# A change to a kernel

A Trainium2 kernel in Tile for eight cores. Each change is traced through the code before it is run; then its result is given, and at the end why.

## The inputs

From the reference program:

~~~python
kernel_name = 'mk_hybrid_d1_jaxref_r8_ecb210'
~~~

The reference program's inputs, by name, type and shape, before any split over the cores:

~~~text
L0_attn_a_x: bfloat16 [4, 1024, 128]
L0_attn_a_Wk: bfloat16 [128, 128]
L0_attn_a_Wq: bfloat16 [128, 128]
L0_attn_a_Wv: bfloat16 [128, 128]
L0_attn_a_Wo: bfloat16 [128, 128]
L0_attn_a_bo: bfloat16 [128]
L0_attn_a_kln_w: bfloat16 [8]
L0_attn_a_kln_b: bfloat16 [8]
L0_attn_a_qln_w: bfloat16 [8]
L0_attn_a_qln_b: bfloat16 [8]
L0_attn_b_ternary_factor_u: bfloat16 [1024, 128]
L0_attn_b_ternary_factor_v: bfloat16 [1024, 128]
L0_ffn_ln1_g: bfloat16 [128]
L0_ffn_ln1_b: bfloat16 [128]
L0_ffn_attn_w: bfloat16 [128, 128]
L0_ffn_ln2_g: bfloat16 [128]
L0_ffn_ln2_b: bfloat16 [128]
L0_ffn_gate_w: bfloat16 [8, 128]
L0_ffn_gate_proj: bfloat16 [8, 512, 128]
L0_ffn_up_proj: bfloat16 [8, 512, 128]
L0_ffn_down_proj: bfloat16 [8, 128, 512]
~~~

## The kernel

This version passes the check below. Parts that the changes do not touch are left out, as marked.

~~~python
from functools import partial as F_
from itertools import chain
import ml_dtypes
import numpy as np
import concourse.tile as tile
from concourse import bass, mybir
from concourse.kernels.custom_comms.operand import DstId, remote_transfer
from concourse.libnrt import (
    PhysicalAddress,
    get_dma_mask_from_physical,
    logical_to_physical_core_id,
)
F32 = mybir.dt.float32
BF = mybir.dt.bfloat16
HF = mybir.dt.float16
AF = mybir.ActivationFunctionType
ALU = mybir.AluOpType
AX = mybir.AxisListType
ET = mybir.EngineType
EPS = 1e-5
GROUPS = [list(range(8))]
SAFE = 75.0
def input_shard_spec():
    return {
        "L0_attn_a_x": (("core_a", "core_b"), None, None),
        "L0_attn_b_ternary_factor_u": ("hbm", None),
        "L0_attn_b_ternary_factor_v": ("hbm", None),
    }
# ... lines 29 to 37 left out
    kk = np.arange(128)[:, None, None]
# ... lines 39 to 46 left out
def kernel(tc, ins, outs):
    nc = tc.nc
    out = outs[0][:]
    W = {k[3:]: v[:] for k, v in ins.items()}
# ... lines 51 to 54 left out
    V, S, G, PE = nc.vector, nc.scalar, nc.gpsimd, nc.tensor
    from contextlib import ExitStack
    with ExitStack() as st:
        con = st.enter_context(tc.tile_pool(name="con", bufs=1))
        psF = st.enter_context(tc.tile_pool(name="psF", bufs=2, space=bass.MemoryType.PSUM))
        psV = st.enter_context(tc.tile_pool(name="psV", bufs=4, space=bass.MemoryType.PSUM))
        sm = st.enter_context(tc.tile_pool(name="sm", bufs=2))
        pd = st.enter_context(tc.tile_pool(name="pd", bufs=2, space=bass.MemoryType.DRAM))
        pstk = ExitStack()
        pf1 = pstk.enter_context(tc.tile_pool(name="pf", bufs=2))
        rst = ExitStack()
        raw = rst.enter_context(tc.tile_pool(name="raw", bufs=1))
        def vps(shape, dt=F32, nm="v"):
            return psV.tile(shape, dt, name=nm, tag="v")
        def fps(nm="f"):
            return psF.tile([128, 2, 512], F32, name=nm, tag="f")
        S.preload_act_table_set("natural_log_exp_and_others")
        xall = raw.tile([128, 8, 128], BF, name="xall")
        nc.sync.dma_start(out=xall[:, 0:4], in_=x[0, 0:512].rearrange("(n p) e -> p n e", p=128))
        nc.scalar.dma_start(out=xall[:, 4:8], in_=x[0, 512:1024].rearrange("(n p) e -> p n e", p=128))
        epst = con.tile([128, 1], F32, name="epst")
        mhalf = con.tile([128, 16], F32, name="mhalf")
        V.memset(epst[:], EPS)
        V.memset(mhalf[:], -0.5)
        LD = nc.sync.dma_start
        ident = con.tile([128, 128], BF, name="ident")
        LD(out=ident[:], in_=nc.inline_tensor(cst["ident"], name="c_ident")[:])
        identh = con.tile([128, 128], HF, name="identh")
        V.tensor_copy(out=identh[:], in_=ident[:])
        wqk = raw.tile([128, 2, 128], BF, name="wqk")
        LD(out=wqk[:, 1], in_=W["attn_a_Wk"])
        LD(out=wqk[:, 0], in_=W["attn_a_Wq"])
        hblk = raw.tile([128, 128], BF, name="hblk")
        LD(out=hblk[:], in_=nc.inline_tensor(cst["hblk"], name="c_hblk")[:])
        wv = raw.tile([128, 128], BF, name="wv")
        LD(out=wv[:], in_=W["attn_a_Wv"])
        hmask = raw.tile([128, 24], BF, name="hmask")
        LD(out=hmask[:], in_=nc.inline_tensor(cst["hmask"], name="c_hmask")[:])
        prm = raw.tile([128, 4, 8], BF, name="prm")
        for i, nm in enumerate(("qln_w", "qln_b", "kln_w", "kln_b")):
            LD(out=prm[:, i], in_=W["attn_a_" + nm].unsqueeze(0).broadcast_to([128, 8]))
        qkp = raw.tile([128, 4], F32, name="qkp")
        causal2 = raw.tile([128, 2, 64], BF, name="causal2")
        LD(out=causal2[:], in_=nc.inline_tensor(cst["causal"], name="c_causal")[:].rearrange("o p f -> p o f"))
        causal = raw.tile([128, 2, 32], BF, name="causal")
        V.tensor_copy(
            out=causal[:].rearrange("p b q -> p (b q)"),
            in_=causal2[:, bass.ds(par, 1)].rearrange("p o f -> p (o f)"),
        )
        aw = raw.tile([128, 128], BF, name="aw")
        LD(out=aw[:], in_=W["ffn_attn_w"])
        gw = raw.tile([8, 128], BF, name="gw")
        LD(out=gw[:], in_=W["ffn_gate_w"])
        wgn = raw.tile([128, 32, 128], BF, name="wgn")
        wun = raw.tile([128, 32, 128], BF, name="wun")
        wdn = raw.tile([128, 8, 512], BF, name="wdn")
        lnp = con.tile([128, 4], BF, name="lnp")
        wo = raw.tile([128, 128], BF, name="wo")
        bo = raw.tile([128, 128], BF, name="bo")
        id32t = con.tile([128, 128], F32, name="id32t")
        xq = raw.tile([128, 2, 2, 128], BF, name="xq")
        xqv = x[0].rearrange("(m q p b) e -> p q m b e", m=2, q=128, p=2, b=2)
        for hf in range(2):
# ... lines 118 to 122 left out
            if hf == 0:
# ... lines 124 to 128 left out
                LD(
                    out=xq[:].rearrange("q m b e -> q m (b e)"),
                    in_=xqv[bass.ds(par, 1)].rearrange("o q m b e -> (o q) m (b e)"),
                )
        fu, fv = W["attn_b_ternary_factor_u"], W["attn_b_ternary_factor_v"]
        fun = con.tile([128, 4, 128], BF, name="fun")
        fvn = con.tile([128, 4, 128], BF, name="fvn")
        LD(out=fun[:], in_=fu.rearrange("(n p) e -> p n e", p=128))
        LD(out=fvn[:], in_=fv.rearrange("(n p) e -> p n e", p=128))
        lnp32 = con.tile([128, 4], F32, name="lnp32")
        xo = con.tile([128, 2, 2, 256], HF, name="xo")
        xr = [con.tile([128, 256], HF, name=f"xr{m}") for m in range(2)]
        gr = [con.tile([128, 256], HF, name=f"gr{m}") for m in range(2)]
        gs = [con.tile([128, 256], HF, name=f"gs{m}") for m in range(2)]
        orv = [con.tile([128, 8, 256], BF, name=f"orv{m}") for m in range(2)]
        omine = [con.tile([128, 256], BF, name=f"omine{m}") for m in range(2)]
        wgT = con.tile([128, 32, 128], HF, name="wgT")
        wuT = con.tile([128, 32, 128], HF, name="wuT")
        wdT = con.tile([128, 32, 128], HF, name="wdT")
        awT = con.tile([128, 128], HF, name="awT")
        gwT = con.tile([128, 8], F32, name="gwT")
        fuT = con.tile([128, 4, 128], HF, name="fuT")
        fvT = con.tile([128, 4, 128], HF, name="fvT")
        def prep_small():
            tp = vps([128, 1024], BF)
            PE.transpose(tp[:, 0:128], aw[:], ident[:])
            PE.transpose(tp[:, 128:136], gw[:], ident[0:8, 0:8])
            V.tensor_copy(out=awT[:], in_=tp[:, 0:128])
            V.tensor_copy(out=gwT[:], in_=tp[:, 128:136])
            V.tensor_copy(out=lnp32[:], in_=lnp[:])
            yield
        def prep_weights(lo, hi):
            wdnv = wdn[:].rearrange("h e (c i) -> h (e c) i", c=4)
            for o in range(lo, hi):
                for src, dst in ((wgn, wgT), (wun, wuT), (wdnv, wdT)):
                    tp = vps([128, 8, 128], BF)
                    for i in range(8):
                        PE.transpose(tp[:, i], src[:, 8 * o + i], ident[:])
                        if i == 3:
                            yield
                    V.tensor_copy(out=dst[:, 8 * o : 8 * o + 8], in_=tp[:])
                    yield
        def prep_b():
            tp = vps([128, 8, 128], BF)
            for i in range(4):
                PE.transpose(tp[:, i], fun[:, i], ident[:])
                PE.transpose(tp[:, 4 + i], fvn[:, i], ident[:])
                if i == 1:
                    yield
            V.tensor_copy(out=fuT[:], in_=tp[:, 0:4])
            V.tensor_copy(out=fvT[:], in_=tp[:, 4:8])
            yield
        def bn(xt, nb, nm):
            s6 = sm.tile([128, nb, 6], F32, name="s6" + nm)
            mv = sm.tile([128, nb, 2], F32, name="mv" + nm)
            for i in range(nb):
                V.bn_stats(out=s6[:, i], in_=xt[:, i])
            for i in range(nb):
                V.bn_aggr(out=mv[:, i], in_=s6[:, i])
            return mv
        x1 = con.tile([128, 4, 128], F32, name="x1")
        x2 = con.tile([128, 4, 128], F32, name="x2")
        A = {}
        SC = float(1.0 / np.sqrt(8.0))
        def attn_setup(pa):
            wm = sm.tile([128, 32], F32, name="wm")
            V.tensor_reduce(
                out=wm[:], in_=wqk[:].rearrange("p a (h s) -> p (a h) s", s=8), axis=AX.X, op=ALU.add
            )
            A["wqkc"] = pa.tile([128, 2, 128], HF, name="wqkc")
            V.scalar_tensor_tensor(
                out=A["wqkc"][:].rearrange("p a (h s) -> p (a h) s", s=8),
                in0=wm[:].unsqueeze(2).broadcast_to([128, 32, 8]), scalar=-0.125,
                in1=wqk[:].rearrange("p a (h s) -> p (a h) s", s=8), op0=ALU.mult, op1=ALU.add,
            )
            pm = sm.tile([128, 4, 8], F32, name="pm")
            V.tensor_tensor(
                out=pm[:], in0=prm[:], in1=hmask[:, 16:24].unsqueeze(1).broadcast_to([128, 4, 8]), op=ALU.mult
            )
            V.tensor_reduce(out=qkp[:], in_=pm[:], axis=AX.X, op=ALU.add)
            A["wqm"] = sm.tile([128, 2, 16], F32, name="wqm")
            for a in range(2):
                V.tensor_tensor(
                    out=A["wqm"][:, a], in0=hmask[:, 0:16], in1=qkp[:, a : a + 1].broadcast_to([128, 16]), op=ALU.mult
                )
            A["kT"] = pa.tile([128, 1024], HF, name="kT")
            A["qm"] = pa.tile([128, 16, 2, 256], HF, name="qm")
            A["va"] = pa.tile([128, 8, 16, 9], BF, name="va")
            V.memset(A["va"][:, :, :, 8:9], 1.0)
            A["xb"] = pa.tile([128, 4, 128], F32, name="xb")
        def guard(pa):
            s2 = sm.tile([128, 4, 8], F32, name="g_s2")
            V.tensor_tensor(out=s2[:], in0=prm[:], in1=prm[:], op=ALU.mult)
            t = sm.tile([128, 4], F32, name="g_t")
            V.tensor_reduce(out=t[:, 0:2], in_=s2[:, 0:4:2], axis=AX.X, op=ALU.max)
            V.tensor_reduce(out=t[:, 2:4], in_=s2[:, 1:4:2], axis=AX.X, op=ALU.add)
            V.scalar_tensor_tensor(
                out=t[:, 0:2], in0=t[:, 0:2], scalar=8.0, in1=t[:, 2:4], op0=ALU.mult, op1=ALU.add
            )
            V.tensor_tensor(out=t[:, 2:3], in0=t[:, 0:1], in1=t[:, 1:2], op=ALU.mult)
            V.tensor_scalar(out=t[:, 3:4], in0=t[:, 2:3], scalar1=SAFE * SAFE * 2.0, scalar2=None, op0=ALU.is_le)
            A["flag"] = pa.tile([128, 1], mybir.dt.int32, name="flag")
            V.tensor_scalar(out=A["flag"][:], in0=t[:, 3:4], scalar1=0.0, scalar2=None, op0=ALU.is_equal)
            A["os"] = pa.tile([128, 4, 128], HF, name="os")
            G.memset(A["os"][:], 0.0)
        def attn_true_max(pa):
            kT, qm, va = A["kT"], A["qm"], A["va"]
            mk = pa.tile([128, 2, 512], BF, name="mk_n")
            nc.sync.dma_start(
                out=mk[:].rearrange("p b k -> p (b k)"),
                in_=nc.inline_tensor(cst["cneg"], name="c_cneg")[:][bass.ds(par, 1)].rearrange("o p f -> p (o f)"),
            )
            ss = pa.tile([128, 1024], F32, name="ss")
            Ps = pa.tile([128, 1024], BF, name="Ps")
            PT = pa.tile([128, 8, 128], BF, name="PT")
            mx = pa.tile([128, 2], F32, name="mx")
            for m in range(2):
                nk = 512 * (m + 1)
                for b in range(2):
                    with tc.For_i(0, 16) as h:
                        sp = [vps([128, 512], F32, "sp") for _ in range(m + 1)]
                        for a in range(m + 1):
                            PE.matmul(
                                sp[a][:], lhsT=qm[:, bass.ds(h, 1), m, 128 * b : 128 * b + 128].rearrange("p o q -> p (o q)"),
                                rhs=kT[:, 512 * a : 512 * a + 512], start=True, stop=True,
                            )
                        V.tensor_tensor(out=ss[:, 512 * m : nk], in0=sp[m][:], in1=mk[:, b], op=ALU.add)
                        if m:
                            V.tensor_copy(out=ss[:, 0:512], in_=sp[0][:])
                        V.tensor_reduce(out=mx[:, 0:1], in_=ss[:, 0:nk], axis=AX.X, op=ALU.max)
                        V.tensor_scalar(out=mx[:, 0:1], in0=mx[:, 0:1], scalar1=-SC, scalar2=None, op0=ALU.mult)
                        S.activation(Ps[:, 0:nk], ss[:, 0:nk], AF.Exp, scale=SC, bias=mx[:, 0:1])
                        tp = vps([128, 8, 128], BF)
                        for kb in range(nk // 128):
                            PE.transpose(tp[:, kb], Ps[:, 128 * kb : 128 * kb + 128], ident[:])
                        V.tensor_copy(out=PT[:, 0 : nk // 128], in_=tp[:, 0 : nk // 128])
                        av = vps([128, 9])
                        for kb in range(nk // 128):
                            PE.matmul(
                                av[:], lhsT=PT[:, kb], rhs=va[:, kb, bass.ds(h, 1)].rearrange("p o s -> p (o s)"),
                                start=(kb == 0), stop=(kb == nk // 128 - 1),
                            )
                        V.reciprocal(out=mx[:, 1:2], in_=av[:, 8:9])
                        V.tensor_scalar(
                            out=A["os"][:, 2 * m + b, bass.ds(h * 8, 8)], in0=av[:, 0:8], scalar1=mx[:, 1:2], scalar2=None, op0=ALU.mult
                        )
            V.memset(A["wqm"][:], 0.0)
        def attn_pro(pa, m):
            xm = xall[:, 4 * m : 4 * m + 4]
            mv = bn(xm, 4, "0")
            rs = sm.tile([128, 4], F32, name="rs0")
            S.activation(rs[:], mv[:, :, 1], AF.Ln, bias=epst[:])
            S.activation(rs[:], rs[:], AF.Exp, scale=-0.5)
            if m == 0:
                attn_setup(pa)
            yield
            xn = pa.tile([128, 4, 128], HF, name=f"xn{m}")
            tp = vps([128, 4, 128], HF)
            for i in range(4):
                V.tensor_scalar(
                    out=xn[:, i], in0=xm[:, i], scalar1=mv[:, i, 0:1], scalar2=rs[:, i : i + 1],
                    op0=ALU.subtract, op1=ALU.mult,
                )
                PE.transpose(tp[:, i], xn[:, i], identh[:])
            xnT = pa.tile([128, 512], HF, name=f"xnT{m}")
            V.tensor_copy(out=xnT[:], in_=tp[:].rearrange("p n e -> p (n e)"))
            yield
            kq = fps("kq")
            kqf = kq[:].rearrange("p a b -> p (a b)")[:, 0:768]
            PE.matmul(kq[:, 0], lhsT=A["wqkc"][:, 1], rhs=xnT[:], start=True, stop=True)
            PE.matmul(
                kq[:, 1, 0:256].rearrange("e (b q) -> e b q", b=2), lhsT=A["wqkc"][:, 0],
                rhs=xnT[:].rearrange("e (q p b) -> e p b q", q=128, p=2, b=2)[:, bass.ds(par, 1)].rearrange(
                    "e o b q -> e (o b) q"
                ),
                start=True, stop=True,
            )
            sq = pa.tile([128, 768], HF, name=f"sq{m}")
            S.activation(sq[:], kqf, AF.Square, scale=0.25)
            yield
            lv = pa.tile([128, 768], F32, name=f"lv{m}")
            for lo, hi in ((0, 512), (512, 768)):
                vp = vps([128, hi - lo], F32, "vp")
                PE.matmul(vp[:], lhsT=hblk[:], rhs=sq[:, lo:hi], start=True, stop=True)
                S.activation(lv[:, lo:hi], vp[:], AF.Ln, bias=epst[:])
            S.activation(lv[:], lv[:], AF.Exp, scale=-0.5)
            yield
            A["fin", m] = (kqf, lv, xnT)
            yield
        def attn_fin(pa, m):
            kqf, lv, xnT = A["fin", m]
            z = pa.tile([128, 768], HF, name=f"z{m}")
            V.tensor_tensor(out=z[:], in0=kqf, in1=lv[:], op=ALU.mult)
            V.tensor_scalar(
                out=A["kT"][:, 512 * m : 512 * m + 512], in0=z[:, 0:512], scalar1=qkp[:, 2:3], scalar2=qkp[:, 3:4],
                op0=ALU.mult, op1=ALU.add,
            )
            for j in range(16):
                (G if j >= 10 else V).tensor_scalar(
                    out=A["qm"][:, j, m], in0=z[:, 512:768], scalar1=A["wqm"][:, 0, j : j + 1],
                    scalar2=A["wqm"][:, 1, j : j + 1], op0=ALU.mult, op1=ALU.add,
                )
            vv = vps([128, 4, 128])
            for i in range(4):
                PE.matmul(vv[:, i], lhsT=xnT[:, 128 * i : 128 * i + 128], rhs=wv[:], start=True, stop=True)
            V.tensor_copy(
                out=A["va"][:, 4 * m : 4 * m + 4, :, 0:8], in_=vv[:].rearrange("p n (h s) -> p n h s", s=8)
            )
        def resid():
            for m in range(2):
                G.tensor_tensor(
                    out=A["xb"][:, 2 * m : 2 * m + 2], in0=xq[:, m],
                    in1=bo[:].unsqueeze(1).broadcast_to([128, 2, 128]), op=ALU.add,
                )
            yield
        def attn_scores(pp, fill):
            kT, qm, va = A["kT"], A["qm"], A["va"]
            avs = []
            todo = []
            started = set()
            def do_av(m, kb, Pv, c):
                av = A["av", m]
                for h in range(4 * c, 4 * c + 4):
                    for b in range(2):
                        PE.matmul(
                            av[:, b, h, 0:9], lhsT=Pv[:, h, b], rhs=va[:, kb, h], start=m not in started,
                            stop=(kb == 4 * m + 3), skip_group_check=True,
                        )
                        started.add(m)
            slot = 0
            for m in range(2):
                A["av", m] = vps([128, 2, 16, 16], F32, "av")
                for kb in range(4 * m + 4):
                    kd = kb - 4 * m
                    qlo = 32 * kd if kd > 0 else 0
                    n = 128 - qlo
                    P = pp.tile([128, 32, 128], BF, name="P")
                    if qlo:
                        G.memzero(P[:, :, 0:qlo])
                    nh = 4 if kd <= 1 else 8
                    for hp in range(16 // nh):
                        sc = fps("sc")
                        w = nh * n
                        for a in range(2):
                            for hh in range(nh // 2):
                                h = nh * hp + a * (nh // 2) + hh
                                PE.matmul(
                                    sc[:, a, hh * 2 * n : (hh + 1) * 2 * n].rearrange("p (b q) -> p b q", b=2),
                                    lhsT=kT[:, 128 * kb : 128 * kb + 128],
                                    rhs=qm[:, h, m].rearrange("p (b q) -> p b q", b=2)[:, :, qlo:128],
                                    start=True, stop=True, skip_group_check=True,
                                )
                        S.activation(
                            P[:, 2 * nh * hp : 2 * nh * (hp + 1), qlo:128].rearrange("p (a c) q -> p a c q", a=2),
                            sc[:, :, 0:w].rearrange("p a (c q) -> p a c q", q=n),
                            AF.Exp, scale=SC,
                        )
                        slot += 1
                        for _ in range(nh // 4):
                            if todo and todo[0][0] <= slot - 2:
                                todo.pop(0)[1]()
                        fill(m, kb, hp)
                    if kd >= 0:
                        reg = P[:].rearrange("p (h b) q -> p h b q", b=2)[:, :, :, qlo : qlo + 32]
                        V.tensor_tensor(
                            out=reg, in0=reg, in1=causal[:].unsqueeze(1).broadcast_to([128, 16, 2, 32]), op=ALU.mult
                        )
                    Pv = P[:].rearrange("p (h b) q -> p h b q", b=2)
                    todo += [(slot, F_(do_av, m, kb, Pv, c)) for c in range(4)]
            for _, f in todo:
                f()
        def attn_tail(m):
            av = A["av", m]
            rc = sm.tile([128, 2, 16], F32, name="rc")
            V.reciprocal(out=rc[:], in_=av[:, :, :, 8])
            o = sm.tile([128, 2, 128], HF, name="o")
            V.tensor_tensor(
                out=o[:].rearrange("p b (h s) -> p b h s", s=8), in0=av[:, :, :, 0:8],
                in1=rc[:].unsqueeze(3).broadcast_to([128, 2, 16, 8]), op=ALU.mult,
            )
            V.copy_predicated(
                out=o[:].rearrange("p b e -> p (b e)"), mask=A["flag"][:].broadcast_to([128, 256]),
                data=A["os"][:, 2 * m : 2 * m + 2].rearrange("p b e -> p (b e)"),
            )
            yield
            tp = vps([128, 2, 128], HF)
            for b in range(2):
                PE.transpose(tp[:, b], o[:, b], identh[:])
            oT = sm.tile([128, 2, 128], HF, name="oT")
            V.tensor_copy(out=oT[:], in_=tp[:])
            yield
            po = vps([128, 2, 128])
            for b in range(2):
                PE.matmul(po[:, b], lhsT=oT[:, b], rhs=wo[:], start=True, stop=True)
            V.tensor_tensor(
                out=x1[:, 2 * m : 2 * m + 2], in0=po[:], in1=A["xb"][:, 2 * m : 2 * m + 2], op=ALU.add
            )
            yield
        def rstd(out_, in_, n, act_rs):
            if act_rs:
                S.activation(out_, in_, AF.Ln)
                S.activation(out_, out_, AF.Exp, scale=-0.5)
            else:
                with tc.high_priority():
                    G.tensor_tensor(out=out_, in0=in_, in1=mhalf[:, 0:n], op=ALU.pow)
        def ffn_pro(pf, xt, R, use_exp=False, act_rs=False):
            mv = bn(xt, 2, "f")
            vv = sm.tile([128, 2, 2], F32, name="vv")
            V.tensor_scalar(out=vv[:, 0], in0=mv[:, :, 1], scalar1=EPS, scalar2=None, op0=ALU.add)
            V.tensor_scalar(
                out=vv[:, 1], in0=mv[:, :, 1], scalar1=1.0 + EPS, scalar2=EPS * EPS, op0=ALU.mult, op1=ALU.add
            )
            rr = sm.tile([128, 2, 2], F32, name="rr")
# ... lines 442 to 444 left out
            y = pf.tile([128, 2, 128], F32, name="y")
            l1 = pf.tile([128, 2, 128], HF, name="l1")
            for i in range(2):
                V.tensor_scalar(
                    out=l1[:, i], in0=xt[:, i], scalar1=mv[:, i, 0:1], scalar2=rr[:, 1, i : i + 1],
                    op0=ALU.subtract, op1=ALU.mult,
                )
            yield
            tp = vps([128, 2, 128], HF)
            for i in range(2):
                PE.transpose(tp[:, i], l1[:, i], identh[:])
            for i in range(2):
                G.tensor_scalar(
                    out=y[:, i], in0=xt[:, i], scalar1=mv[:, i, 0:1], scalar2=rr[:, 0, i : i + 1],
                    op0=ALU.subtract, op1=ALU.mult,
                )
            l1T = pf.tile([128, 2, 128], HF, name="l1T")
            S.activation(l1T[:], tp[:], AF.Identity, bias=lnp32[:, 1:2], scale=lnp32[:, 0:1])
            yield
            yield
            hp = vps([128, 2, 128])
            for i in range(2):
                PE.matmul(hp[:, i], lhsT=l1T[:, i], rhs=awT[:], start=True, stop=True)
            h = pf.tile([128, 2, 128], F32, name="h")
            V.tensor_tensor(out=h[:], in0=hp[:], in1=y[:], op=ALU.add)
            R["acc"] = pf.tile([128, 2, 128], F32, name="acc")
            G.tensor_tensor(out=R["acc"][:], in0=h[:], in1=xt, op=ALU.add)
            mv2 = bn(h, 2, "g")
            r2 = sm.tile([128, 2], F32, name="r2")
            V.tensor_scalar(out=r2[:], in0=mv2[:, :, 1], scalar1=EPS, scalar2=None, op0=ALU.add)
            rstd(r2[:], r2[:], 2, act_rs)
            for _ in range(3):
                yield
            t0 = pf.tile([128, 2, 128], F32, name="t0")
            for i in range(2):
                V.tensor_scalar(
                    out=t0[:, i], in0=h[:, i], scalar1=mv2[:, i, 0:1], scalar2=r2[:, i : i + 1],
                    op0=ALU.subtract, op1=ALU.mult,
                )
            yield
            tq = vps([128, 2, 128])
            for i in range(2):
                PE.transpose(tq[:, i], t0[:, i], id32t[:])
            tT = R["tT"] = pf.tile([128, 256], HF, name="tT")
            tT32 = pf.tile([128, 256], F32, name="tT32")
            V.tensor_scalar(
                out=tT32[:], in0=tq[:].rearrange("p n e -> p (n e)"), scalar1=lnp[:, 2:3], scalar2=lnp[:, 3:4],
                op0=ALU.mult, op1=ALU.add,
            )
            S.activation(
                tT[:], tq[:].rearrange("p n e -> p (n e)"), AF.Identity, bias=lnp32[:, 3:4], scale=lnp32[:, 2:3]
            )
            yield
            yield
            lp = vps([128, 2, 8])
            for i in range(2):
                PE.matmul(lp[:, i], lhsT=tT32[:, 128 * i : 128 * i + 128], rhs=gwT[:], start=True, stop=True)
            lg = sm.tile([128, 2, 8], F32, name="lg")
            V.tensor_copy(out=lg[:], in_=lp[:])
            top = sm.tile([128, 2, 8], F32, name="top")
            for i in range(2):
                V.max(out=top[:, i], in_=lg[:, i])
            s12 = sm.tile([128, 2, 1], F32, name="s12")
            V.tensor_tensor(out=s12[:], in0=top[:, :, 0:1], in1=top[:, :, 1:2], op=ALU.add)
            cw = R["cw"] = sm.tile([128, 2, 8], F32, name="cw")
            V.scalar_tensor_tensor(
                out=cw[:], in0=lg[:], scalar=2.0, in1=s12[:].broadcast_to([128, 2, 8]), op0=ALU.mult, op1=ALU.subtract
            )
            mk = sm.tile([128, 2, 8], F32, name="mk")
            V.tensor_tensor(out=mk[:], in0=lg[:], in1=top[:, :, 1:2].broadcast_to([128, 2, 8]), op=ALU.is_ge)
            if use_exp:
                S.activation(cw[:], cw[:], AF.Exp, scale=-1.0)
                V.tensor_scalar(out=cw[:], in0=cw[:], scalar1=1.0, scalar2=None, op0=ALU.add)
                V.reciprocal(out=cw[:], in_=cw[:])
            else:
                S.activation(cw[:], cw[:], AF.Tanh, scale=0.5)
                V.tensor_scalar(out=cw[:], in0=cw[:], scalar1=0.5, scalar2=0.5, op0=ALU.mult, op1=ALU.add)
            V.tensor_tensor(out=cw[:], in0=cw[:], in1=mk[:], op=ALU.mult)
            yield
        def ffn_both(pf, R, xouts, need, done):
            items = [(m, e) for m in range(2) for e in range(8)]
            st_g, st_a = {}, {}
            def gate(m, e):
                if e == 0:
                    need(m)
                gp = fps("g")
                gv = gp[:].rearrange("p a f -> p (a f)").rearrange("p (c n) -> p c n", n=256)
                for c in range(4):
                    PE.matmul(gv[:, c], lhsT=wgT[:, 4 * e + c], rhs=R[m]["tT"][:], start=True, stop=True)
                sg = st_g[m, e] = pf.tile([128, 4, 256], HF, name="sg", bufs=3)
                S.activation(sg[:], gv, AF.Silu)
            def up_(m, e):
                act = st_a[m, e] = pf.tile([128, 4, 256], HF, name="act", bufs=3)
                for c0 in (0, 2):
                    up = vps([128, 2, 256])
                    for c in range(2):
                        PE.matmul(up[:, c], lhsT=wuT[:, 4 * e + c0 + c], rhs=R[m]["tT"][:], start=True, stop=True)
                    V.tensor_tensor(out=act[:, c0 : c0 + 2], in0=up[:], in1=st_g[m, e][:, c0 : c0 + 2], op=ALU.mult)
            def down(m, e):
                act, cw, acc = st_a[m, e], R[m]["cw"], R[m]["acc"]
# ... lines 545 to 559 left out
                else:
                    oe = pf.tile([128, 2, 128], F32, name="oe", bufs=3)
# ... lines 562 to 577 left out
        def mix(main, *others):
            for _ in main:
                for o in others:
                    next(o, None)
            for o in others:
                for _ in o:
                    pass
        def spread(g, n):
            for _ in g:
                for _ in range(n):
                    yield
        def wait_(n, g):
            for _ in range(n):
                yield
            yield from g
        def mix2(main, *others):
            for _ in main:
                for o in others:
                    next(o, None)
        def run(g):
            for _ in g:
                pass
        def b_pro(cc, xt, m):
            xm = xt[:, 2 * m : 2 * m + 2]
            mv = bn(xm, 2, "b")
            rb = sm.tile([128, 2], F32, name="rb")
# ... lines 604 to 607 left out
            xn = sm.tile([128, 2, 128], HF, name="xnb")
# ... lines 609 to 620 left out
        Gsb = con.tile([128, 8, 128], F32, name="Gsb")
        def attn_b(pb, pb2, pq, cc, xt):
            xf = xo[:].rearrange("p m a f -> p (m a f)")
            live = {}
            def prep_a(cp, nm, lo, hi):
                if lo == 0:
                    live[nm, cp] = pb2.tile([128, 1024], HF, name=nm)
                wt = fuT if nm == "uT" else fvT
                ps = vps([128, hi - lo])
                PE.matmul(ps[:], lhsT=wt[:, cp], rhs=xf[:, lo:hi], start=True, stop=True)
                dst = live[nm, cp][:, lo:hi]
                if nm == "vT":
                    S.copy(dst, ps[:])
                else:
                    V.tensor_copy(out=dst, in_=ps[:])
            def prep_v(cp):
                vT = live["vT", cp]
                v1 = pb.tile([128, 8, 128], HF, name="v1")
# ... lines 639 to 644 left out
                vr = pb2.tile([128, 4, 8, 128], HF, name="vr")
                live["vr", cp] = vr
                vd = pd.tile([128, 1024], HF, name="vd")
# ... lines 648 to 653 left out
            def prep_u(cp):
                uT = live["uT", cp]
                ut = pb2.tile([128, 8, 128], HF, name="ut")
                live["ut", cp] = ut
                tp = vps([128, 8, 128], HF)
                for i in range(8):
                    PE.transpose(tp[:, i], uT[:, 128 * i : 128 * i + 128], identh[:])
                V.tensor_copy(out=ut[:], in_=tp[:])
            def f_mm(cp, sb, th):
                if ("qt", cp) not in live:
                    live["qt", cp] = pb2.tile([128, 2, 8, 2, 512], HF, name="qt")
                qh = live["qh", cp, sb, th] = pq.tile([128, 2, 512], HF, name="qh")
# ... lines 666 to 674 left out
            def f_tr(cp, sb, th):
                V.transpose(
                    out=live["qt", cp][:, th, sb].rearrange("p c f -> p (c f)").bitcast(F32),
                    in_=live["qh", cp, sb, th][:].rearrange("p c f -> p (c f)").bitcast(F32),
                )
            def v2_step(cp, th, s0, s1):
# ... lines 681 to 691 left out
                if ("v2s", cp) not in live:
                    live["v2s", cp] = pb2.tile([128, 2, 512], HF, name="v2s")
# ... lines 694 to 696 left out
            def v1_step(cp, q):
                if q == 0:
                    live["v1p", cp] = [vps([128, 256], F32, f"v1p{g}") for g in range(4)]
                v1p, vr = live["v1p", cp], live["vr", cp]
                qtv = live["qt", cp][:].rearrange("p h s c (J k t) -> p c h J t s k", J=8, t=2)
                for Jr in range(2 * q, 2 * q + 2):
                    J = Jr
                    JB, Jq = J // 4, J % 4
                    for t in range(2):
                        for ci in range(2):
                            for g in range(4):
                                PE.matmul(
                                    v1p[g][64 * ci : 64 * ci + 64].rearrange("p (s k) -> p s k", k=32),
                                    lhsT=vr[32 * g : 32 * g + 32, Jq, 2 * JB + t, 64 * ci : 64 * ci + 64],
                                    rhs=qtv[32 * g : 32 * g + 32, ci, J // 8, J % 8, t],
                                    start=(Jr == 0 and t == 0), stop=(Jr == 15 and t == 1), skip_group_check=True,
                                )
                if q == 7:
                    v1s = pb.tile([128, 8, 4, 32], HF, name="v1s")
                    live["v1s", cp] = v1s
                    for g in range(4):
                        dst = v1s[:, :, g]
                        src = v1p[g][:].rearrange("p (s k) -> p s k", k=32)
                        V.tensor_scalar(out=dst, in0=src, scalar1=2.0**-10, scalar2=None, op0=ALU.mult)
            OWN, PEER = (0, 1, 4, 5), (2, 3, 6, 7)
            def proj(cp, blocks, dst, add=None):
                v1s, v2s = live["v1s", cp], live["v2s", cp]
                nb_ = len(blocks)
                gp = vps([128, nb_, 128])
                for i, tb in enumerate(blocks):
                    o = 128 * (tb % 4)
                    PE.matmul(
                        gp[:, i], lhsT=v2s[:, tb // 4, o : o + 128], rhs=fvn[:, cp],
                        start=(i == 0), stop=False, skip_group_check=True,
                    )
                for i, tb in enumerate(blocks):
                    PE.matmul(
                        gp[:, i], lhsT=v1s[:, tb].rearrange("p g k -> p (g k)"), rhs=fun[:, cp],
                        start=False, stop=True, skip_group_check=True,
                    )
                if add is None:
                    V.tensor_copy(out=dst, in_=gp[:])
                else:
                    V.tensor_tensor(out=dst, in0=gp[:], in1=add, op=ALU.add)
            def proj_all(cp, own):
                d = Gsb[:, 0:4] if own else Gsb[:, 4:8]
                proj(cp, OWN if own else PEER, d, (xt[:] if own else None) if cp == 0 else d)
            def proj_last(m):
                sl = slice(4 + 2 * m, 6 + 2 * m)
                proj(3, PEER[2 * m : 2 * m + 2], gs[m][:].rearrange("p (n e) -> p n e", n=2), Gsb[:, sl])
                send(cc, 2 + m, gr[m], gs[m][:])
                d = Gsb[:, 2 * m : 2 * m + 2]
                proj(3, OWN[2 * m : 2 * m + 2], d, d)
            pend = []
            def steps(*ss):
                for t_ in ss:
                    f_mm(*t_)
                    pend.append(F_(f_tr, *t_))
            with tc.manual_schedule(engines={ET.PE, ET.DVE}):
# ... lines 756 to 758 left out
                prep_a(0, "uT", 0, 512)
                next(bp)
                steps((0, 0, 0), (0, 1, 0))
                next(bp)
                steps((0, 2, 0))
                run(bp)
                pend.pop(0)()
                steps((0, 3, 0))
# ... lines 767 to 780 left out
                for cp in range(4):
                    pv, nx = cp - 1, cp + 1
                    P = [[] for _ in range(8)]
                    if cp:
# ... lines 785 to 789 left out
                        P[4] += [F_(v2_step, pv, 1, 4, 8)]
                        P[5 if cp == 3 else 6] += [F_(proj_all, pv, False), F_(proj_all, pv, True)]
                    if cp < 3:
                        P[3 if cp else 4] += [F_(prep_a, nx, "vT", 0, 512)]
                        P[4] += [F_(prep_a, nx, "vT", 512, 1024)]
                        P[5] += [F_(prep_a, nx, "uT", 0, 512), F_(prep_a, nx, "uT", 512, 1024), F_(prep_v, nx)]
                        P[6] += [F_(prep_u, nx)]
                        P[7] += [F_(v2_step, cp, 0, 0, 8)]
                    else:
                        P[6] += [F_(v2_step, 3, 0, 0, 8)]
                        P[7] += [F_(v1_step, 3, q) for q in range(4)]
                    for bu in range(0 if cp else 4, 8):
                        steps((cp, (2 * bu) % 8, bu // 4), (cp, (2 * bu) % 8 + 1, bu // 4))
                        for f in P[bu]:
# ... lines 804 to 814 left out
                proj_last(1)
        def send(cc, slot, dst, src):
            for arm in tc.SwitchCoreId([ET.Pool], n=512):
                node = arm.node_id_4
# ... lines 819 to 824 left out
                cc.remote_dma_fused(
                    [
                        remote_transfer(
                            dst_ids=[DstId(rid=pa_.rid, pnc=pa_.pnc)], dma_engine_mask=mask,
                            remote_sem=cc.sems[slot].sem, src=src, dst=dst[:],
                        )
                    ]
                )
            cc.wait_inc(cc.sems[slot], 16, acquire=[dst[:]])
        ov = out.rearrange("t (m q p b) e -> m q t (p b e)", m=2, q=128, p=2, b=2)
        def finish(cc, m, xm):
            V.tensor_copy(out=omine[m][:], in_=xm.rearrange("p n e -> p (n e)"))
            cc.remote_dma_broadcast_einops(orv[m][:], omine[m][:], remote_sem=cc.sems[4 + m], repeat="R p f -> S p R f")
        def store(cc, m):
            cc.wait_inc(cc.sems[4 + m], 16, acquire=[orv[m][:]])
            nc.sync.dma_start(
                out=ov[m], in_=orv[m][:].rearrange("q (t p) f -> q t (p f)", p=2)
            )
        shared = [t[:] for t in xr + gr + orv]
        with tc.collective(replica_groups=GROUPS, shared_outs=shared, sems=6) as cc:
            pf = pf1
            R = [{}, {}]
            pa = rst.enter_context(tc.tile_pool(name="pa", bufs=1))
            pp = rst.enter_context(tc.tile_pool(name="pp", bufs=4))
            ap0, ap1 = attn_pro(pa, 0), attn_pro(pa, 1)
            next(ap0)
            guard(pa)
            mix(ap0, ap1)
            unsafe = nc.values_load(A["flag"][0:1, 0:1], min_val=0, max_val=1)
            with tc.If(unsafe > 0):
                attn_fin(pa, 0)
                attn_fin(pa, 1)
                attn_true_max(pa)
            with tc.manual_schedule(engines={ET.PE, ET.DVE, ET.Pool}):
                attn_fin(pa, 0)
                attn_fin(pa, 1)
                pw = chain(prep_small(), prep_weights(0, 2))
                fp0 = chain(resid(), attn_tail(0), ffn_pro(pf, x1[:, 0:2], R[0], use_exp=True))
                def fill(m, kb, hp):
                    if m == 0 and kb == 0 or m == 1 and (kb < 4 and hp % 2 or kb in (4, 5)):
                        next(pw, None)
                    if m == 1 and kb >= 2:
                        next(fp0, None)
                attn_scores(pp, fill)
                run(pw)
                run(fp0)
            with tc.manual_schedule(engines={ET.PE, ET.DVE}):
                pw = chain(prep_weights(2, 4), prep_b())
                ch = chain(attn_tail(1), ffn_pro(pf, x1[:, 2:4], R[1]))
                bq = []
                def need(m):
                    if m:
                        run(ch)
                def done(m):
                    if m == 0:
                        bq.append(spread(b_pro(cc, x2, 0), 3))
                mo = ffn_both(pf, R, [x2[:, 0:2], x2[:, 2:4]], need, done)
                for k, _ in enumerate(mo):
                    next(ch, None)
                    if k % 3:
                        next(pw, None)
                    if bq:
                        next(bq[0], None)
                run(bq[0])
            rst.close()
            pstk.close()
            with tc.tile_pool(name="pb", bufs=1) as pb, tc.tile_pool(name="pb2", bufs=2) as pb2, tc.tile_pool(name="pq", bufs=16) as pq:
                attn_b(pb, pb2, pq, cc, x2)
            with tc.tile_pool(name="pf2", bufs=2) as pf:
                R = [{}, {}]
                x3, x4 = x1, x2
                def x3_(m):
                    V.tensor_tensor(
                        out=x3[:, 2 * m : 2 * m + 2], in0=gr[m][:].rearrange("p (n e) -> p n e", n=2),
                        in1=Gsb[:, 2 * m : 2 * m + 2], op=ALU.add,
                    )
                    yield
                with tc.manual_schedule(engines={ET.PE, ET.DVE}):
                    run(x3_(0))
                    run(ffn_pro(pf, x3[:, 0:2], R[0]))
                    ch = chain(x3_(1), ffn_pro(pf, x3[:, 2:4], R[1]))
                    def need(m):
                        if m:
                            run(ch)
                    def done(m):
                        finish(cc, m, x4[:, 2 * m : 2 * m + 2])
                    for _ in ffn_both(pf, R, [x4[:, 0:2], x4[:, 2:4]], need, done):
                        next(ch, None)
            store(cc, 0)
            store(cc, 1)
~~~

## The check

Each version is built for the chip and then run in the instruction-level simulator with its race detector on. The run must end, and the outputs must be finite and agree with the reference within bounds. A version can fail by a data race, a semaphore race, a deadlock, NaN or inf, wrong values, a read of memory that it has not written, or a refusal by the build. The simulator fills memory that was never written with NaN and refuses most reads of bytes that still belong to an earlier tile. Tile gives a tile its slot at its first write; tiles of one tag take their slots in the order in which the code first writes them, while other ready work may be reordered; a deadlock over slots is found when the kernel is built.

## Change 1, to the kernel above

~~~diff
--- before.py
+++ after.py
@@ -246,15 +246,15 @@
                 nk = 512 * (m + 1)
                 for b in range(2):
                     with tc.For_i(0, 16) as h:
-                        sp = [vps([128, 512], F32, "sp") for _ in range(m + 1)]
+                        sp = fps("sp")
                         for a in range(m + 1):
                             PE.matmul(
-                                sp[a][:], lhsT=qm[:, bass.ds(h, 1), m, 128 * b : 128 * b + 128].rearrange("p o q -> p (o q)"),
+                                sp[:, a], lhsT=qm[:, bass.ds(h, 1), m, 128 * b : 128 * b + 128].rearrange("p o q -> p (o q)"),
                                 rhs=kT[:, 512 * a : 512 * a + 512], start=True, stop=True,
                             )
-                        V.tensor_tensor(out=ss[:, 512 * m : nk], in0=sp[m][:], in1=mk[:, b], op=ALU.add)
+                        V.tensor_tensor(out=ss[:, 512 * m : nk], in0=sp[:, m], in1=mk[:, b], op=ALU.add)
                         if m:
-                            V.tensor_copy(out=ss[:, 0:512], in_=sp[0][:])
+                            V.tensor_copy(out=ss[:, 0:512], in_=sp[:, 0])
                         V.tensor_reduce(out=mx[:, 0:1], in_=ss[:, 0:nk], axis=AX.X, op=ALU.max)
                         V.tensor_scalar(out=mx[:, 0:1], in0=mx[:, 0:1], scalar1=-SC, scalar2=None, op0=ALU.mult)
                         S.activation(Ps[:, 0:nk], ss[:, 0:nk], AF.Exp, scale=SC, bias=mx[:, 0:1])
@@ -293,47 +293,57 @@
             xnT = pa.tile([128, 512], HF, name=f"xnT{m}")
             V.tensor_copy(out=xnT[:], in_=tp[:].rearrange("p n e -> p (n e)"))
             yield
-            kq = fps("kq")
-            kqf = kq[:].rearrange("p a b -> p (a b)")[:, 0:768]
-            PE.matmul(kq[:, 0], lhsT=A["wqkc"][:, 1], rhs=xnT[:], start=True, stop=True)
+            if m == 0:
+                kq = fps("kq")
+                kk, kq_ = kq[:, 0], kq[:, 1, 0:256]
+            else:
+                kk, kq_ = vps([128, 512], F32, "kk")[:], vps([128, 256], F32, "kq_")[:]
+            PE.matmul(kk, lhsT=A["wqkc"][:, 1], rhs=xnT[:], start=True, stop=True)
             PE.matmul(
-                kq[:, 1, 0:256].rearrange("e (b q) -> e b q", b=2), lhsT=A["wqkc"][:, 0],
+                kq_.rearrange("e (b q) -> e b q", b=2), lhsT=A["wqkc"][:, 0],
                 rhs=xnT[:].rearrange("e (q p b) -> e p b q", q=128, p=2, b=2)[:, bass.ds(par, 1)].rearrange(
                     "e o b q -> e (o b) q"
                 ),
                 start=True, stop=True,
             )
+            parts = ((0, 512, kk), (512, 768, kq_))
             sq = pa.tile([128, 768], HF, name=f"sq{m}")
-            S.activation(sq[:], kqf, AF.Square, scale=0.25)
+            for lo, hi, src in parts:
+                S.activation(sq[:, lo:hi], src, AF.Square, scale=0.25)
             yield
             lv = pa.tile([128, 768], F32, name=f"lv{m}")
-            for lo, hi in ((0, 512), (512, 768)):
+            for lo, hi, _ in parts:
                 vp = vps([128, hi - lo], F32, "vp")
                 PE.matmul(vp[:], lhsT=hblk[:], rhs=sq[:, lo:hi], start=True, stop=True)
                 S.activation(lv[:, lo:hi], vp[:], AF.Ln, bias=epst[:])
-            S.activation(lv[:], lv[:], AF.Exp, scale=-0.5)
-            yield
-            A["fin", m] = (kqf, lv, xnT)
+                S.activation(lv[:, lo:hi], lv[:, lo:hi], AF.Exp, scale=-0.5)
+            yield
+            A["fin", m] = (parts, lv, xnT)
             yield
         def attn_fin(pa, m):
-            kqf, lv, xnT = A["fin", m]
+            parts, lv, xnT = A["fin", m]
             z = pa.tile([128, 768], HF, name=f"z{m}")
-            V.tensor_tensor(out=z[:], in0=kqf, in1=lv[:], op=ALU.mult)
+            for lo, hi, src in parts:
+                V.tensor_tensor(out=z[:, lo:hi], in0=src, in1=lv[:, lo:hi], op=ALU.mult)
             V.tensor_scalar(
                 out=A["kT"][:, 512 * m : 512 * m + 512], in0=z[:, 0:512], scalar1=qkp[:, 2:3], scalar2=qkp[:, 3:4],
                 op0=ALU.mult, op1=ALU.add,
             )
-            for j in range(16):
+            for j in (10, 11, 12, 13, 14, 15, 0, 1, 2, 3, 4, 5, 6, 7, 8, 9):
                 (G if j >= 10 else V).tensor_scalar(
                     out=A["qm"][:, j, m], in0=z[:, 512:768], scalar1=A["wqm"][:, 0, j : j + 1],
                     scalar2=A["wqm"][:, 1, j : j + 1], op0=ALU.mult, op1=ALU.add,
                 )
+                if j in (0, 3, 6):
+                    yield
+            yield
             vv = vps([128, 4, 128])
             for i in range(4):
                 PE.matmul(vv[:, i], lhsT=xnT[:, 128 * i : 128 * i + 128], rhs=wv[:], start=True, stop=True)
             V.tensor_copy(
                 out=A["va"][:, 4 * m : 4 * m + 4, :, 0:8], in_=vv[:].rearrange("p n (h s) -> p n h s", s=8)
             )
+            yield
         def resid():
             for m in range(2):
                 G.tensor_tensor(
@@ -385,7 +395,7 @@
                         )
                         slot += 1
                         for _ in range(nh // 4):
-                            if todo and todo[0][0] <= slot - 2:
+                            if todo and todo[0][0] <= slot - 3:
                                 todo.pop(0)[1]()
                         fill(m, kb, hp)
                     if kd >= 0:
@@ -852,16 +862,22 @@
             mix(ap0, ap1)
             unsafe = nc.values_load(A["flag"][0:1, 0:1], min_val=0, max_val=1)
             with tc.If(unsafe > 0):
-                attn_fin(pa, 0)
-                attn_fin(pa, 1)
+                run(attn_fin(pa, 0))
+                run(attn_fin(pa, 1))
                 attn_true_max(pa)
             with tc.manual_schedule(engines={ET.PE, ET.DVE, ET.Pool}):
-                attn_fin(pa, 0)
-                attn_fin(pa, 1)
-                pw = chain(prep_small(), prep_weights(0, 2))
+                pw = chain(prep_weights(0, 2), prep_small())
+                next(pw)
+                next(pw)
+                run(attn_fin(pa, 0))
+                fin1 = attn_fin(pa, 1)
                 fp0 = chain(resid(), attn_tail(0), ffn_pro(pf, x1[:, 0:2], R[0], use_exp=True))
                 def fill(m, kb, hp):
-                    if m == 0 and kb == 0 or m == 1 and (kb < 4 and hp % 2 or kb in (4, 5)):
+                    if m == 0 and kb > 0:
+                        next(fin1, None)
+                    if m == 1 and kb == 0 and hp == 0:
+                        run(fin1)
+                    if m == 1 and kb < 6 and hp % 2:
                         next(pw, None)
                     if m == 1 and kb >= 2:
                         next(fp0, None)
~~~

### Trace

1. The hunks, in order.
   - `attn_true_max`: the `sp` list of tag "v" tiles becomes one `fps("sp")` tile (tag "f", two banks).
   - `attn_pro`: for m=1 the projection moves from `fps` to two "v" tiles, `kk` [128,512] and `kq_` [128,256]. Square and the second Exp are split by `parts`.
   - `attn_fin`: becomes a generator; z is written in two pieces, the Pool heads come first, and there are five yields.
   - `attn_scores`: the `todo` lag goes from 2 to 3.
   - Main body: `run(...)` wraps the `attn_fin` calls. `pw` becomes `chain(prep_weights(0, 2), prep_small())` with two early `next`s. `fin1` is fed from `fill`, and the `fill` condition for `pw` changes.

2. PSUM slots before the If. psF has 2 x 2 banks and psV has 4 x 1, so all 8 banks are taken. In `mix`, "v" tiles come as ap0's `tp`, ap1's `tp`, ap0's two `vp`, then ap1's `kk` and `kq_`, then ap1's two `vp`. Only `kk` and `kq_` stay live until z of m=1, so the two later `vp` have two slots. Each matmul output fits one bank: 512 or 256 fp32.

3. The If body. Is there room for `sp = fps("sp")`? `kq` of m=0 holds one "f" slot, because `attn_fin(pa, 0)` reads it again after the If. The other slot serves `sp`, one per iteration. In "v", `kk` and `kq_` hold two slots, leaving two for `tp` and `av`. For m=0 only `sp[:, 0]` is written and only `sp[:, m]` with m=0 is read, while the copy of `sp[:, 0]` is under `if m:`, where both halves are written. `run` drains the generators, so kT, qm and va are complete before `attn_true_max`.

4. `attn_fin` legality. `V.tensor_tensor(out=z[:, lo:hi], in0=src, in1=lv[:, lo:hi])` has one PSUM input, on VectorE. The Pool operations read z and wqm in SBUF, so nothing sends GpSimd to PSUM. The reordered j list still covers 0..15.

5. `fin1` in the manual schedule. `fill` calls it for m=0, kb>0: four calls at kb=1 reach the yields after j=0, 3, 6 and the loop; the call at kb=2 hp=0 allocates `vv`. The first call writes z and so ends `kk` and `kq_`. Before that, "v" holds `kk` and `kq_`, and two slots are free: `av` of m=0 is first written only at slot 7. `va[:, 4:8]`, kT's second half and `qm[:, :, 1]` are written before m=1. `run(fin1)` comes only after the first m=1 scores, but the generator has already finished by then, as kb=2 and kb=3 give four more calls.

6. The lag. Slots: kb=0 ends at slot 4, kb=1 at 8, kb=2 at 10, kb=3 at 12 (nh=8 gives two trips and two pops per trip).
   - kb=0's four chunks pop at 7, 8, 9, 9; kb=1's at 11, 11, 12, 12.
   - kb=2's pop at 13 to 16 and kb=3's at 17 to 20.
   - P has 4 buffers. The fifth P (m=1, kb=0) is first written after slot 12 and needs kb=0's buffer, already consumed at slot 9. The seventh, after slot 20, needs kb=2's, consumed at 16.
   - `av` of m=0 is complete at slot 20, the end of m=1 kb=1; `attn_tail(0)` runs from kb=2 on. No cycle appears.

7. `pw` order. Who writes `lnp32`, `awT` and `gwT`, and when? In the printed code only `prep_small` does: `V.tensor_copy(out=lnp32[:], in_=lnp[:])` and its neighbours. `prep_weights(0, 2)` has 2 x 3 x 2 = 12 yields, so `prep_small` runs on the 13th `next`. Two are spent up front. The rest come from `if m == 1 and kb < 6 and hp % 2`, that is hp=1 and hp=3: kb=0 gives numbers 3, 4; kb=1 gives 5, 6; kb=2 gives 7, 8; kb=3 gives 9, 10; kb=4 gives 11, 12; kb=5 hp=1 gives 13. `prep_small` is therefore issued at m=1, kb=5, hp=1.

8. `fp0` order. `next(fp0)` is called on every hp from kb=2: numbers 1 to 4 at kb=2, 5 to 8 at kb=3, 9 to 12 at kb=4, 13 to 16 at kb=5.
   - Number 1 is `resid`; 2, 3, 4 are `attn_tail(0)`.
   - Counting only the printed lines, number 5 is `ffn_pro` up to l1.
   - So counted, number 6, at kb=3 hp=1, is `S.activation(l1T[:], tp[:], AF.Identity, bias=lnp32[:, 1:2], scale=lnp32[:, 0:1])`.
   - So counted, number 7 is the bare yield.
   - So counted, number 8, at kb=3 hp=3, is `PE.matmul(hp[:, i], lhsT=l1T..., rhs=awT[:])`.

9. Does anything write `lnp32` or `awT` before that? By kb=3 hp=1 `pw` has had 9 steps, all in `prep_weights`. Before the change, `prep_small` led the chain and ran at m=0, kb=0. Both tiles come from `con`, and no other printed line writes them. Lines 442 to 444 are left out; each yield hidden there would delay number 6 by one trip, and reaching kb=5 hp=1 would need eight of them, more than three lines are likely to give. The other left-out regions before this point, the last of which ends at line 128, precede both tiles' creation. So the activation reads `lnp32`, and the matmul reads `awT`, before the code writes either.

10. Could scheduling save it? Dependencies follow the traced order: the read is recorded first, so the later copy is ordered after it, not before. PE and DVE are also held to code order by `manual_schedule`. Counting only the printed lines, `gwT` is first read at number 14 (kb=5 hp=1), where `fill` calls `next(pw)` first, so that one is just in time; the other two are about two key blocks early.

11. Weighing. Slots, PSUM operands, the lag and `fin1` all close. The certain fault, on every schedule, is the read of `lnp32` and then `awT` before their only writer, moved behind the weights by the new chain. It should surface as a read of unwritten memory, met when the tile without a writer is read; a build-time complaint about such a tile is the nearest alternative. The forecast is failure by an uninitialised read.

Verdict before the run: it reads memory that it has not written, or goes out of bounds (chance of passing: 4 in 100).

### Result

The version read memory that it had not written, or went out of bounds.

~~~text
concourse.bass_interp.WorkerFailure: Worker process crashed during simulation: 1 (exit code 1), 2 (exit code 1), 3 (exit code 1), 4 (exit code 1), 5 (exit code 1), 6 (exit code 1), 7 (exit code 1), 8 (exit code 1)
Worker 1 raised RuntimeError: Attempt to read data for sbuf tensor lnp32_182 (id: 31) accessed memory that's uninitialized
(The other workers' errors are in this exception's `raised`, and on stderr.)
~~~

## Trying a fix

Step 9 of the trace found this fault: `lnp32_182` in the message is the `lnp32` that the `l1T` activation reads. `prep_small` must be issued ahead of `fp0`; running it before the two early `next(pw)` calls also covers `awT` and keeps the weight steps whole.

~~~diff
--- before.py
+++ after.py
@@ -867,5 +867,6 @@
                 attn_true_max(pa)
             with tc.manual_schedule(engines={ET.PE, ET.DVE, ET.Pool}):
-                pw = chain(prep_weights(0, 2), prep_small())
+                run(prep_small())
+                pw = prep_weights(0, 2)
                 next(pw)
                 next(pw)
~~~

The three copies in `prep_small` now precede every read of `lnp32`, `awT` and `gwT`. The new risk is one more "v" tile while `kk` and `kq_` are held: its `tp` and the first weight `tp` fill the two free slots, and both are copied out before `vv` needs one. The twelve weight steps still end at kb=4, with no half-filled tile across `attn_fin(pa, 0)`. A hidden second fault remains possible, but a pass is likely. Chance of passing: 88 in 100.

The patched version passed the check.

The run confirms that issuing `prep_small` first clears the uninitialised read, and that no second fault stops the check; the patched version was not run on a chip. The patch cures the fault. It gives up one part of the change, the constants' place behind the weights: their transposes and copies now precede `attn_fin(pa, 0)` in PE and DVE order. Directly after `run(attn_fin(pa, 0))` is another place, which no run tested.

## Why change 1 failed

The rule comes from the check: a version can fail by a read of memory that it has not written. Tile takes dependencies from code order, so a read issued ahead of its only writer has no earlier write to wait for. Before the change, `chain(prep_small(), prep_weights(0, 2))` protected these lines. On a chip (not run) the activation would take whatever SBUF held as scale and bias, so nothing would make the results right.

The trace in hindsight. Steps 7 to 9 decided it, and their conclusion holds: they set the issue of `prep_small` against the first reads in `fp0`. Step 9 rested in part on unprinted lines of `ffn_pro`, and said so. The result settles that no hidden yields delayed the read enough. The failing run stopped before it could show the early `awT` read; the patched version puts that copy ahead of its read as well.

To carry over. When a change moves a generator that writes a shared tile, or alters the calls that drive it or its reader, count the `next` calls to that write and to the first read. Then place both in code order: the write must come first.
